# A change to a kernel

A Trainium2 kernel in Tile. Each change is traced through the code before it is run; then its result is given, and at the end why.

## The inputs

The reference program's inputs, by name, type and shape:

~~~text
x: float32 [16, 128, 256]
ctx_512: float32 [16, 128, 128]
itok_BxS2xS_0_7: int32 [16, 128, 128]
L0_attn_Wq: float32 [256, 256]
L0_attn_bq: float32 [256]
L0_attn_Wk: float32 [256, 256]
L0_attn_bk: float32 [256]
L0_attn_Wv: float32 [256, 256]
L0_attn_bv: float32 [256]
L0_attn_Wo: float32 [256, 256]
L0_attn_bo: float32 [256]
L0_xattn_proj_in: float32 [8, 512, 256]
L0_xattn_proj_out: float32 [8, 256, 512]
L0_ffn_weight: float32 [256, 256]
~~~

## The kernel

This version passes the check below.

~~~python
from contextlib import ExitStack
import concourse.bass as bass
import concourse.tile as tile
from concourse import mybir
from concourse.bass import ts
from concourse.masks import make_causal_mask, make_identity
from concourse._compat import with_exitstack
F32 = mybir.dt.float32
BF16 = mybir.dt.bfloat16
I32 = mybir.dt.int32
AF = mybir.ActivationFunctionType
ALU = mybir.AluOpType
AX = mybir.AxisListType
P = 128
MASKED = -1e30
TAKEN = -3e38
MAGIC = 12582912.0
@with_exitstack
def decoder_kernel(ctx: ExitStack, tc: tile.TileContext, i: dict, out: bass.AP):
    nc = tc.nc
    NB, S, D = 16, 128, 256
    NH, DH, TOPK = 16, 16, 32
    E, DFF = 8, 512
    TB = 4
    T = TB * S
    NT = NB // TB
    DC = D // P
    FC = DFF // P
    HG = 4
    NG = NH // HG
    VW = DH + 1
    SCALE = 1.0 / (DH ** 0.5)
    const = ctx.enter_context(tc.tile_pool(name="const", bufs=1))
    wts = ctx.enter_context(tc.tile_pool(name="wts", bufs=1))
    b1 = ctx.enter_context(tc.tile_pool(name="b1", bufs=1))
    b2 = ctx.enter_context(tc.tile_pool(name="b2", bufs=2))
    b3 = ctx.enter_context(tc.tile_pool(name="b3", bufs=3))
    b4 = ctx.enter_context(tc.tile_pool(name="b4", bufs=4))
    PS = bass.MemoryType.PSUM
    ps = ctx.enter_context(tc.tile_pool(name="ps", bufs=4, space=PS))
    psh = ctx.enter_context(tc.tile_pool(name="psh", bufs=2, space=PS))
    psacc = ctx.enter_context(tc.tile_pool(name="psacc", bufs=1, space=PS))
    def psum(name):
        return ps.tile([P, 512], F32, tag="ps", name=name)
    def load(t):
        xT = b1.tile([P, DC, T], F32, tag="xT", name=f"xT{t}")
        nc.sync.dma_start(xT, i["xT"][:, ts(t, T)].rearrange("(c p) s -> p c s", p=P))
        x = b2.tile([P, TB, D], F32, tag="x", name=f"x{t}")
        nc.sync.dma_start(x, i["x"][ts(t, T), :].rearrange("(b p) d -> p b d", p=P))
        return xT, x
    def load_gates(t):
        w = b2.tile([P, TB, S], F32, tag="ctx", name=f"ctx{t}")
        nc.sync.dma_start(w, i["ctx_512"][ts(t, TB)].rearrange("b k s -> k b s"))
        n = b2.tile([P, TB, S], I32, tag="tok", name=f"tok{t}")
        nc.sync.dma_start(n, i["itok"][ts(t, TB)].rearrange("b k s -> k b s"))
        return w, n
    def weight(name):
        w = wts.tile([P, DC, D], F32, tag=name, name=name)
        nc.sync.dma_start(w, i[name].rearrange("(c p) o -> p c o", p=P))
        return w
    wqT, wkT = weight("WqT"), weight("WkT")
    loaded = load(0)
    wvT = weight("WvT")
    bq = const.tile([P, DC], F32, name="bq")
    bk = const.tile([P, DC], F32, name="bk")
    nc.scalar.dma_start(bq, i["bq"])
    nc.scalar.dma_start(bk, i["bk"])
    bv = const.tile([P, D], F32, name="bv")
    bo = const.tile([P, D], F32, name="bo")
    nc.scalar.dma_start(bv, i["bv"].partition_broadcast(P))
    nc.scalar.dma_start(bo, i["bo"].partition_broadcast(P))
    woT = weight("WoT")
    gates = load_gates(0)
    hada = weight("hada")
    wf = weight("Wf")
    w_in = wts.tile([P, E, DC, DFF], F32, name="w_in")
    w_out = wts.tile([P, E, FC, D], F32, name="w_out")
    for e in range(E):
        nc.sync.dma_start(w_in[:, e], i["w_in"][e].rearrange("(c p) d -> p c d", p=P))
        nc.sync.dma_start(w_out[:, e], i["w_out"][e].rearrange("(c p) d -> p c d", p=P))
    ident = const.tile([P, P], F32, name="ident")
    make_identity(nc, ident)
    ident16 = const.tile([P, P], BF16, name="ident16")
    nc.vector.tensor_copy(ident16, ident)
    causal = const.tile([P, HG, S], BF16, name="causal")
    for j in range(HG):
        make_causal_mask(nc, causal[:, j], MASKED)
    ones = const.tile([P, P], F32, name="ones")
    nc.gpsimd.memset(ones, 1.0)
    eps = const.tile([P, 1], F32, name="eps")
    nc.gpsimd.memset(eps, 1e-5)
    rows = const.tile([P, 8], F32, name="rows")
    nc.gpsimd.memset(rows, 1.0)
    nc.gpsimd.affine_select(
        out=rows, in_=rows, compare_op=ALU.is_ge, fill=0.0, base=0, pattern=[[-DH, 8]], channel_multiplier=1
    )
    nc.gpsimd.affine_select(
        out=rows, in_=rows, compare_op=ALU.is_ge, fill=0.0, base=DH - 1, pattern=[[DH, 8]], channel_multiplier=-1
    )
    def transpose_chunks(dst, src, name):
        pt = psum(name)
        for c in range(DC):
            nc.tensor.transpose(pt[:, ts(c, P)], src[:, ts(c, P)], ident)
        nc.scalar.copy(dst, pt[:, :D].rearrange("p (c s) -> p c s", c=DC))
    def layernorm(dst, src, name):
        mv = b2.tile([P, TB, 2], F32, tag="mv", name=f"mv_{name}")
        for b in range(TB):
            st = b2.tile([P, 6], F32, tag="st", name=f"st_{name}_{b}")
            nc.vector.bn_stats(st, src[:, b])
            nc.vector.bn_aggr(mv[:, b], st)
        sd = b2.tile([P, TB], F32, tag="sd", name=f"sd_{name}")
        nc.scalar.activation(sd, mv[:, :, 1], AF.Sqrt, bias=eps)
        rstd = b2.tile([P, TB], F32, tag="rstd", name=f"rstd_{name}")
        nc.vector.reciprocal(rstd, sd)
        for b in range(TB):
            nc.vector.tensor_scalar(
                dst[:, b], src[:, b], mv[:, b, 0:1], rstd[:, b : b + 1], ALU.subtract, ALU.mult
            )
    def values(t, xT, x):
        v = b2.tile([P, TB, NH, VW], F32, tag="v", name=f"v{t}")
        nc.gpsimd.memset(v[:, :, :, DH:VW], 1.0)
        for b in range(TB):
            pv = psum(f"pv{t}_{b}")
            for c in range(DC):
                nc.tensor.matmul(pv[:, :D], xT[:, c, ts(b, S)], wvT[:, c], start=c == 0, stop=c == DC - 1)
            nc.vector.tensor_tensor(
                v[:, b, :, 0:DH],
                pv[:, :D].rearrange("p (h d) -> p h d", h=NH),
                bv.rearrange("p (h d) -> p h d", h=NH),
                ALU.add,
            )
            nc.gpsimd.tensor_tensor(x[:, b], x[:, b], bo, ALU.add)
        return v
    def queries_keys(t, c, xT):
        got = []
        for w, bias, tag in ((wqT, bq, "qT"), (wkT, bk, "kT")):
            pp = psum(f"p{tag}{t}_{c}")
            for cc in range(DC):
                nc.tensor.matmul(pp, w[:, cc, ts(c, P)], xT[:, cc], start=cc == 0, stop=cc == DC - 1)
            s = b2.tile([P, T], F32, tag=tag, name=f"{tag}{t}_{c}")
            nc.scalar.activation(s, pp, AF.Identity, bias=bias[:, c : c + 1])
            got.append(s)
        return got
    def attn_scores(n, qT, kT, g, b):
        qm = b2.tile([P, HG, S], F32, tag="qm", name=f"qm{n}")
        for j in range(HG):
            h = g % 2 * HG + j
            nc.scalar.mul(qm[:, j], qT[:, ts(b, S)], rows[:, h : h + 1])
        psc = psum(f"psc{n}")
        nc.tensor.matmul(psc, ident16, causal.rearrange("p h k -> p (h k)"), start=True, stop=False)
        for j in range(HG):
            nc.tensor.matmul(psc[:, ts(j, S)], qm[:, j], kT[:, ts(b, S)], start=False, stop=j == HG - 1)
        sc = b3.tile([P, HG, S], F32, tag="sc", name=f"sc{n}")
        nc.scalar.copy(sc.rearrange("p h k -> p (h k)"), psc)
        return sc
    def attn_weights(n, sc):
        wk = b2.tile([P, HG, S], F32, tag="wk", name=f"wk{n}")
        m8 = b2.tile([P, HG, TOPK], F32, tag="m8", name=f"m8{n}")
        nb = b2.tile([P, HG], F32, tag="nb", name=f"nb{n}")
        ex = b2.tile([P, HG, S], F32, tag="ex", name=f"ex{n}")
        for r in range(TOPK // 8):
            left = wk if r else sc
            for j in range(HG):
                nc.vector.max(m8[:, j, ts(r, 8)], left[:, j])
            if r == 0:
                nc.vector.tensor_scalar(nb, m8[:, :, 0], -SCALE, None, ALU.mult)
                for j in range(HG):
                    nc.scalar.activation(ex[:, j], sc[:, j], AF.Exp, bias=nb[:, j : j + 1], scale=SCALE)
            for j in range(HG):
                nc.vector.match_replace(wk[:, j], m8[:, j, ts(r, 8)], left[:, j], TAKEN)
        p = b2.tile([P, HG, S], F32, tag="p", name=f"p{n}")
        nc.vector.scalar_tensor_tensor(p, wk, TAKEN, ex, ALU.is_equal, ALU.mult)
        return p
    def attn_apply(n, p, v, o, g, b):
        ppt = psum(f"ppt{n}")
        for j in range(HG):
            nc.tensor.transpose(ppt[:, ts(j, S)], p[:, j], ident)
        pT = b2.tile([P, HG * S], F32, tag="pT", name=f"pT{n}")
        nc.scalar.copy(pT, ppt)
        pav = psum(f"pav{n}")
        av = pav[:, : HG * VW].rearrange("p (h d) -> p h d", h=HG)
        for j in range(HG):
            nc.tensor.matmul(av[:, j], pT[:, ts(j, S)], v[:, b, g * HG + j], start=True, stop=True)
        rd = b2.tile([P, HG], F32, tag="rd", name=f"rd{n}")
        nc.vector.reciprocal(rd, av[:, :, DH])
        nc.vector.tensor_tensor(
            o[:, b, ts(g, HG * DH)].rearrange("p (h d) -> p h d", h=HG),
            av[:, :, 0:DH],
            rd.unsqueeze(2).to_broadcast([P, HG, DH]),
            ALU.mult,
        )
    def attn_end(t, o, x, at):
        r = b1.tile([P, TB, D], F32, tag="r", name=f"r1_{t}")
        for b in range(TB):
            oT = b4.tile([P, DC, S], F32, tag="tT", name=f"oT{t}_{b}")
            transpose_chunks(oT, o[:, b], f"poT{t}_{b}")
            py = psum(f"py{t}_{b}")
            for c in range(DC):
                nc.tensor.matmul(py[:, :D], oT[:, c], woT[:, c], start=c == 0, stop=c == DC - 1)
            nc.vector.tensor_tensor(r[:, b], py[:, :D], x[:, b], ALU.add)
            if b % 2:
                yield LIGHT
        x1 = b1.tile([P, TB, D], F32, tag="x1", name=f"x1_{t}")
        layernorm(x1, r, f"a{t}")
        x1T = b1.tile([P, DC, T], F32, tag="x1T", name=f"x1T{t}")
        for b in range(TB):
            transpose_chunks(x1T[:, :, ts(b, S)], x1[:, b], f"px1{t}_{b}")
        at.update(x1=x1, x1T=x1T)
        yield LIGHT
    class Experts:
        def __init__(self, t, x1T, gates):
            self.t, self.x1T, (self.w, self.tok) = t, x1T, gates
            self.acc = psacc.tile([P, DC, T], F32, tag="acc", name=f"acc{t}")
            self.waiting = None
        def gate(self, e):
            m = b2.tile([P, TB, S], F32, tag="gm", name=f"gm{self.t}_{e}")
            nc.vector.scalar_tensor_tensor(m, self.tok, float(e), self.w, ALU.is_equal, ALU.mult)
            pg = psum(f"pg{self.t}_{e}")
            nc.tensor.matmul(pg, ones, m.rearrange("p b s -> p (b s)"), start=True, stop=True)
            g = b2.tile([P, T], F32, tag="gate", name=f"gate{self.t}_{e}")
            nc.scalar.copy(g, pg)
            return g
        def down(self):
            if self.waiting is None:
                return
            e, f, hg = self.waiting
            for c in range(DC):
                nc.tensor.matmul(
                    self.acc[:, c],
                    w_out[:, e, f, ts(c, P)],
                    hg,
                    start=(e, f) == (0, 0),
                    stop=(e, f) == (E - 1, FC - 1),
                )
            self.waiting = None
        def half(self, n):
            e = n // 2
            if n % 2 == 0:
                self.g = self.gate(e)
            for f in range(n % 2 * 2, n % 2 * 2 + 2):
                ph = psh.tile([P, T], F32, tag="ph", name=f"ph{self.t}_{e}_{f}")
                for c in range(DC):
                    nc.tensor.matmul(
                        ph, w_in[:, e, c, ts(f, P)], self.x1T[:, c], start=c == 0, stop=c == DC - 1
                    )
                hg = b3.tile([P, T], F32, tag="hg", name=f"hg{self.t}_{e}_{f}")
                nc.vector.scalar_tensor_tensor(hg, ph, 0.0, self.g, ALU.max, ALU.mult)
                self.down()
                self.waiting = (e, f, hg)
        def end(self):
            self.down()
            aT = b1.tile([P, DC, T], F32, tag="aT", name=f"aT{self.t}")
            for c in range(DC):
                nc.scalar.copy(aT[:, c], self.acc[:, c])
            return aT
    wfT = wts.tile([P, DC, D], F32, name="wfT")
    def ternary():
        for c in range(DC):
            s = b2.tile([P, 1], F32, tag="ws", name=f"ws{c}")
            nc.vector.tensor_reduce(s, wf[:, c], AX.X, ALU.add, apply_absolute_value=True)
            nc.vector.tensor_scalar(s, s, 1.0 / D, 1e-5, ALU.mult, ALU.max)
            rs = b2.tile([P, 1], F32, tag="wrs", name=f"wrs{c}")
            nc.vector.reciprocal(rs, s)
            up = b2.tile([P, D], F32, tag="q", name=f"wup{c}")
            nc.vector.tensor_scalar(up, wf[:, c], rs, 0.5, ALU.mult, ALU.is_gt)
            lo = b2.tile([P, D], F32, tag="xh", name=f"wlo{c}")
            nc.vector.tensor_scalar(lo, wf[:, c], rs, -0.5, ALU.mult, ALU.is_lt)
            nc.vector.tensor_tensor(up, up, lo, ALU.subtract)
            nc.vector.scalar_tensor_tensor(up, up, s, wf[:, c], ALU.mult, ALU.subtract)
            nc.vector.tensor_tensor(up, up, wf[:, c], ALU.add)
            transpose_chunks(wfT[:, :, ts(c, P)], up, f"pwf{c}")
    def quantize(xh, n):
        s = b2.tile([P, 1], F32, tag="qs", name=f"qs{n}")
        nc.vector.tensor_reduce(s, xh, AX.X, ALU.max, apply_absolute_value=True)
        nc.vector.tensor_scalar(s, s, 1e-5, 1.0 / 7.0, ALU.max, ALU.mult)
        rs = b2.tile([P, 1], F32, tag="qrs", name=f"qrs{n}")
        nc.vector.reciprocal(rs, s)
        q = b2.tile([P, D], F32, tag="q", name=f"q{n}")
        nc.vector.tensor_scalar(q, xh, rs, MAGIC, ALU.mult, ALU.add)
        nc.vector.tensor_scalar(q, q, MAGIC, 7.0, ALU.subtract, ALU.min)
        nc.vector.tensor_scalar(q, q, -8.0, s, ALU.max, ALU.mult)
        nc.gpsimd.tensor_tensor(q, q, xh, ALU.subtract)
        nc.gpsimd.tensor_tensor(q, q, xh, ALU.add)
        return q
    def ffn(t, aT, x1):
        r = b1.tile([P, TB, D], F32, tag="r", name=f"r2_{t}")
        for b in range(TB):
            pa = psum(f"pa{t}_{b}")
            for c in range(DC):
                nc.tensor.transpose(pa[:, ts(c, P)], aT[:, c, ts(b, S)], ident)
            nc.vector.tensor_tensor(r[:, b], pa[:, :D], x1[:, b], ALU.add)
        x2 = b1.tile([P, TB, D], F32, tag="x2", name=f"x2_{t}")
        layernorm(x2, r, f"e{t}")
        yield LIGHT
        y = b1.tile([P, TB, D], F32, tag="y", name=f"y{t}")
        for pair in (range(0, 2), range(2, 4)):
            q = {}
            for b in pair:
                x2T = b4.tile([P, DC, S], F32, tag="tT", name=f"x2T{t}_{b}")
                transpose_chunks(x2T, x2[:, b], f"px2{t}_{b}")
                ph = psum(f"pxh{t}_{b}")
                for c in range(DC):
                    nc.tensor.matmul(ph[:, :D], x2T[:, c], hada[:, c], start=c == 0, stop=c == DC - 1)
                xh = b2.tile([P, D], F32, tag="xh", name=f"xh{t}_{b}")
                nc.scalar.copy(xh, ph[:, :D])
                q[b] = quantize(xh, f"{t}_{b}")
            yield LIGHT
            for b in pair:
                qT = b4.tile([P, DC, S], F32, tag="tT", name=f"qT{t}_{b}")
                transpose_chunks(qT, q[b], f"pq2{t}_{b}")
                py = psum(f"pf{t}_{b}")
                for c in range(DC):
                    nc.tensor.matmul(py[:, :D], qT[:, c], wfT[:, c], start=c == 0, stop=c == DC - 1)
                nc.vector.tensor_tensor(x2[:, b], py[:, :D], x2[:, b], ALU.add)
            yield LIGHT
        layernorm(y, x2, f"f{t}")
        nc.sync.dma_start(out[ts(t, T), :].rearrange("(b p) d -> p b d", p=P), y)
        yield LIGHT
    LIGHT, HEAVY = 1, 4
    STEPS = (3 + 6) * LIGHT + 2 * E * HEAVY
    def rest(t, o, x, gates):
        at = {}
        yield from attn_end(t, o, x, at)
        experts = Experts(t, at["x1T"], gates)
        for n in range(2 * E):
            experts.half(n)
            yield HEAVY
        yield from ffn(t, experts.end(), at["x1"])
    PER_C = (NG // DC) * TB
    PER_T = DC * PER_C
    inputs, vals, qk, outs, scores, todo = {0: loaded}, {}, {}, {}, {}, {}
    token_gates = {0: gates}
    def project(k):
        t, c = divmod(k, DC)
        if t == NT:
            return
        qk[k] = queries_keys(t, c, inputs[t][0])
        if c == 0:
            vals[t] = values(t, *inputs[t])
        if c == DC - 1 and t + 1 < NT:
            inputs[t + 1] = load(t + 1)
            token_gates[t + 1] = load_gates(t + 1)
    def score(u):
        if u < NT * PER_T:
            g, b = divmod(u % PER_T, TB)
            scores[u] = attn_scores(u, *qk[u // PER_C], g, b)
    def apply(u, p):
        t, (g, b) = u // PER_T, divmod(u % PER_T, TB)
        attn_apply(u, p, vals[t], outs[t], g, b)
        if u % PER_T == PER_T - 1:
            todo[t] = rest(t, outs[t], inputs[t][1], token_gates[t])
    project(0)
    score(0)
    last = None
    done = 0
    for u in range(NT * PER_T):
        t, n = divmod(u, PER_T)
        if n == 0:
            outs[t] = b2.tile([P, TB, D], F32, tag="o", name=f"o{t}")
        if u % PER_C == PER_C - 2:
            project(u // PER_C + 1)
        score(u + 1)
        p = attn_weights(u, scores.pop(u))
        if last:
            apply(*last)
        last = (u, p)
        if t > 0:
            if n == 0:
                done = 0
            while done * PER_T < STEPS * (n + 1):
                done += next(todo[t - 1])
        elif n == PER_T - 1:
            ternary()
    apply(*last)
    for _ in todo[NT - 1]:
        pass
def kernel(**inputs):
    import numpy as np
    import concourse.bacc as bacc
    from concourse.bass_utils import run_bass_kernel_spmd
    a = {k: np.asarray(v) for k, v in inputs.items()}
    D, P_ = 256, 128
    x = a["x"].reshape(-1, D)
    h = np.array([[1.0]])
    while h.shape[0] < D:
        h = np.block([[h, h], [h, -h]])
    laid = {
        "x": x,
        "xT": x.T,
        "ctx_512": a["ctx_512"],
        "itok": a["itok_BxS2xS_0_7"],
        "WqT": a["L0_attn_Wq"].T,
        "WkT": a["L0_attn_Wk"].T,
        "WvT": a["L0_attn_Wv"].T,
        "WoT": a["L0_attn_Wo"].T,
        "bq": a["L0_attn_bq"].reshape(2, P_).T,
        "bk": a["L0_attn_bk"].reshape(2, P_).T,
        "bv": a["L0_attn_bv"],
        "bo": a["L0_attn_bo"],
        "w_in": a["L0_xattn_proj_in"].transpose(0, 2, 1),
        "w_out": a["L0_xattn_proj_out"].transpose(0, 2, 1),
        "Wf": a["L0_ffn_weight"],
        "hada": (h / np.sqrt(D)).astype(np.float32),
    }
    nc = bacc.Bacc("TRN2", target_bir_lowering=False, num_devices=1)
    arrays, args = {}, {}
    for name, v in laid.items():
        v = np.ascontiguousarray(v)
        arrays[f"in_{name}"] = v
        args[name] = nc.dram_tensor(f"in_{name}", v.shape, mybir.dt.from_np(v.dtype), kind="ExternalInput").ap()
    out = nc.dram_tensor("out_y", x.shape, F32, kind="ExternalOutput").ap()
    with tile.TileContext(nc) as tc:
        decoder_kernel(tc, args, out)
    r = run_bass_kernel_spmd(nc, [arrays], core_ids=[0])
    return r.results[0]["out_y"].reshape(a["x"].shape)
~~~

## The check

Each version is built for the chip and then run in the instruction-level simulator with its race detector on. The run must end, and the outputs must be finite and agree with the reference within bounds. A version can fail by a data race, a semaphore race, a deadlock, NaN or inf, wrong values, a read of memory that it has not written, or a refusal by the build. The simulator fills memory that was never written with NaN and refuses most reads of bytes that still belong to an earlier tile. Tile gives a tile its slot at its first write; tiles of one tag take their slots in the order in which the code first writes them, while other ready work may be reordered; a deadlock over slots is found when the kernel is built. The race detector takes semaphore waits and drains, with what follows from them, as order. Queue order serves between TensorE's matmuls and transposes, except in the row-tile case below; on another engine it does not order a compute instruction's write after an earlier compute instruction's read, whatever the distance. It also counts as data races, when nothing orders them, two engines on one PSUM bank and 32-partition quadrant, reads included; two matmuls from different row tiles of one tiling mode into one bank and quadrant; and two Pool instructions in which different Q7 cores both read or both write the same 16 partitions, the cores being counted from each operand's start partition. A wait on an engine's compute instruction covers its earlier compute instructions. Most reads of SBUF or PSUM bytes last written under another tensor's name are refused, padding included.

## Change 1, to the kernel above

~~~diff
--- before.py
+++ after.py
@@ -3,7 +3,7 @@
 import concourse.tile as tile
 from concourse import mybir
 from concourse.bass import ts
-from concourse.masks import make_causal_mask, make_identity
+from concourse.masks import make_identity
 from concourse._compat import with_exitstack
 F32 = mybir.dt.float32
 BF16 = mybir.dt.bfloat16
@@ -15,35 +15,35 @@
 MASKED = -1e30
 TAKEN = -3e38
 MAGIC = 12582912.0
+def view(ap, offset, dims):
+    return bass.AP(ap.tensor, ap.offset + offset, [ap.ap[0], *dims])
 @with_exitstack
 def decoder_kernel(ctx: ExitStack, tc: tile.TileContext, i: dict, out: bass.AP):
     nc = tc.nc
     NB, S, D = 16, 128, 256
     NH, DH, TOPK = 16, 16, 32
     E, DFF = 8, 512
-    TB = 4
+    TB = 2
     T = TB * S
     NT = NB // TB
     DC = D // P
     FC = DFF // P
-    HG = 4
-    NG = NH // HG
-    VW = DH + 1
+    HC = NH // DC
+    NQ = S // 16
     SCALE = 1.0 / (DH ** 0.5)
     const = ctx.enter_context(tc.tile_pool(name="const", bufs=1))
     wts = ctx.enter_context(tc.tile_pool(name="wts", bufs=1))
     b1 = ctx.enter_context(tc.tile_pool(name="b1", bufs=1))
     b2 = ctx.enter_context(tc.tile_pool(name="b2", bufs=2))
     b3 = ctx.enter_context(tc.tile_pool(name="b3", bufs=3))
-    b4 = ctx.enter_context(tc.tile_pool(name="b4", bufs=4))
     PS = bass.MemoryType.PSUM
     ps = ctx.enter_context(tc.tile_pool(name="ps", bufs=4, space=PS))
     psh = ctx.enter_context(tc.tile_pool(name="psh", bufs=2, space=PS))
-    psacc = ctx.enter_context(tc.tile_pool(name="psacc", bufs=1, space=PS))
-    def psum(name):
-        return ps.tile([P, 512], F32, tag="ps", name=name)
+    pso = ctx.enter_context(tc.tile_pool(name="pso", bufs=2, space=PS))
+    def psum(name, dtype=F32):
+        return ps.tile([P, 512], dtype, tag="ps", name=name)
     def load(t):
-        xT = b1.tile([P, DC, T], F32, tag="xT", name=f"xT{t}")
+        xT = b2.tile([P, DC, T], F32, tag="xT", name=f"xT{t}")
         nc.sync.dma_start(xT, i["xT"][:, ts(t, T)].rearrange("(c p) s -> p c s", p=P))
         x = b2.tile([P, TB, D], F32, tag="x", name=f"x{t}")
         nc.sync.dma_start(x, i["x"][ts(t, T), :].rearrange("(b p) d -> p b d", p=P))
@@ -71,7 +71,8 @@
     nc.scalar.dma_start(bo, i["bo"].partition_broadcast(P))
     woT = weight("WoT")
     gates = load_gates(0)
-    hada = weight("hada")
+    hada = wts.tile([P, P], F32, name="hada")
+    nc.sync.dma_start(hada, i["hada"][0:P, 0:P])
     wf = weight("Wf")
     w_in = wts.tile([P, E, DC, DFF], F32, name="w_in")
     w_out = wts.tile([P, E, FC, D], F32, name="w_out")
@@ -82,178 +83,231 @@
     make_identity(nc, ident)
     ident16 = const.tile([P, P], BF16, name="ident16")
     nc.vector.tensor_copy(ident16, ident)
-    causal = const.tile([P, HG, S], BF16, name="causal")
-    for j in range(HG):
-        make_causal_mask(nc, causal[:, j], MASKED)
-    ones = const.tile([P, P], F32, name="ones")
-    nc.gpsimd.memset(ones, 1.0)
-    eps = const.tile([P, 1], F32, name="eps")
-    nc.gpsimd.memset(eps, 1e-5)
-    rows = const.tile([P, 8], F32, name="rows")
-    nc.gpsimd.memset(rows, 1.0)
+    cm8 = const.tile([P, HC, 16], F32, name="cm8")
+    nc.gpsimd.memset(cm8, 0.0)
     nc.gpsimd.affine_select(
-        out=rows, in_=rows, compare_op=ALU.is_ge, fill=0.0, base=0, pattern=[[-DH, 8]], channel_multiplier=1
+        out=cm8, in_=cm8, compare_op=ALU.is_ge, fill=MASKED, base=0, pattern=[[-16, HC], [-1, 16]], channel_multiplier=1
     )
     nc.gpsimd.affine_select(
-        out=rows, in_=rows, compare_op=ALU.is_ge, fill=0.0, base=DH - 1, pattern=[[DH, 8]], channel_multiplier=-1
+        out=cm8, in_=cm8, compare_op=ALU.is_ge, fill=0.0, base=0, pattern=[[-16, HC], [0, 16]], channel_multiplier=1
     )
-    def transpose_chunks(dst, src, name):
-        pt = psum(name)
-        for c in range(DC):
-            nc.tensor.transpose(pt[:, ts(c, P)], src[:, ts(c, P)], ident)
-        nc.scalar.copy(dst, pt[:, :D].rearrange("p (c s) -> p c s", c=DC))
+    cmask = const.tile([P, 16], F32, name="cmask")
+    nc.vector.tensor_reduce(cmask, cm8.rearrange("p h k -> p k h"), AX.X, ALU.add)
+    def zeroed(shape, n, name):
+        got = []
+        for k in range(n):
+            z = const.tile(shape, F32, name=f"{name}{k}")
+            nc.any.memset(z, 0.0)
+            got.append(z)
+        return got
+    qblks = zeroed([P, TB, NQ, HC, 16], 2, "qblk")
+    vms = zeroed([P, NH, 64], 2 * TB, "vm")
+    wks = zeroed([P, 768], 3, "wk")
+    exs = zeroed([P, 768], 2, "ex")
+    pTs = zeroed([P, HC, S], 2, "pT")
+    def room(n):
+        return 64 * n if n < 4 else 256 + 128 * (n - 4)
+    def keys(n):
+        return slice(room(n), room(n) + 16 * (n + 1))
     def layernorm(dst, src, name):
         mv = b2.tile([P, TB, 2], F32, tag="mv", name=f"mv_{name}")
         for b in range(TB):
             st = b2.tile([P, 6], F32, tag="st", name=f"st_{name}_{b}")
             nc.vector.bn_stats(st, src[:, b])
             nc.vector.bn_aggr(mv[:, b], st)
-        sd = b2.tile([P, TB], F32, tag="sd", name=f"sd_{name}")
-        nc.scalar.activation(sd, mv[:, :, 1], AF.Sqrt, bias=eps)
+        var = b2.tile([P, TB], F32, tag="var", name=f"var_{name}")
+        nc.gpsimd.tensor_scalar(var, mv[:, :, 1], 1e-5, None, ALU.add)
         rstd = b2.tile([P, TB], F32, tag="rstd", name=f"rstd_{name}")
-        nc.vector.reciprocal(rstd, sd)
+        nc.scalar.activation(rstd, var, AF.Ln)
+        nc.scalar.activation(rstd, rstd, AF.Exp, scale=-0.5)
+        nc.gpsimd.tensor_tensor(var, var, rstd, ALU.mult)
+        nc.gpsimd.tensor_tensor(var, var, rstd, ALU.mult)
+        nc.gpsimd.tensor_scalar(var, var, -0.5, 1.5, ALU.mult, ALU.add)
+        nc.gpsimd.tensor_tensor(rstd, rstd, var, ALU.mult)
         for b in range(TB):
             nc.vector.tensor_scalar(
                 dst[:, b], src[:, b], mv[:, b, 0:1], rstd[:, b : b + 1], ALU.subtract, ALU.mult
             )
+    def queries_keys(t, c, xT):
+        pp = psum(f"pqk{t}_{c}").rearrange("p (w s) -> p w s", w=2)
+        for j, w in enumerate((wqT, wkT)):
+            for cc in range(DC):
+                nc.tensor.matmul(
+                    pp[:, j], w[:, cc, ts(c, P)], xT[:, cc], start=cc == 0, stop=cc == DC - 1
+                )
+        qT = b2.tile([P, TB, S], F32, tag="qT", name=f"qT{t}_{c}")
+        nc.scalar.activation(
+            qT, pp[:, 0].rearrange("p (b s) -> p b s", b=TB), AF.Identity, bias=bq[:, c : c + 1]
+        )
+        kT = b3.tile([P, TB, S], F32, tag="kT", name=f"kT{t}_{c}")
+        nc.scalar.activation(
+            kT, pp[:, 1].rearrange("p (b s) -> p b s", b=TB), AF.Identity, bias=bk[:, c : c + 1]
+        )
+        qblk = qblks[(t * DC + c) % len(qblks)]
+        for h in range(HC):
+            nc.sync.dma_start(
+                qblk[ts(h, DH), :, :, h].rearrange("p b m q -> p (b m) q"),
+                qT[ts(h, DH)].rearrange("p b (m q) -> p (b m) q", q=16),
+            )
+        return qblk, kT
     def values(t, xT, x):
-        v = b2.tile([P, TB, NH, VW], F32, tag="v", name=f"v{t}")
-        nc.gpsimd.memset(v[:, :, :, DH:VW], 1.0)
         for b in range(TB):
             pv = psum(f"pv{t}_{b}")
             for c in range(DC):
                 nc.tensor.matmul(pv[:, :D], xT[:, c, ts(b, S)], wvT[:, c], start=c == 0, stop=c == DC - 1)
+            vm = vms[(t * TB + b) % len(vms)]
             nc.vector.tensor_tensor(
-                v[:, b, :, 0:DH],
-                pv[:, :D].rearrange("p (h d) -> p h d", h=NH),
-                bv.rearrange("p (h d) -> p h d", h=NH),
+                view(vm, 0, [[256, 4], [80, 4], [1, DH]]),
+                pv[:, :D].rearrange("p (g h d) -> p g h d", g=4, h=4),
+                bv.rearrange("p (g h d) -> p g h d", g=4, h=4),
                 ALU.add,
             )
             nc.gpsimd.tensor_tensor(x[:, b], x[:, b], bo, ALU.add)
-        return v
-    def queries_keys(t, c, xT):
-        got = []
-        for w, bias, tag in ((wqT, bq, "qT"), (wkT, bk, "kT")):
-            pp = psum(f"p{tag}{t}_{c}")
-            for cc in range(DC):
-                nc.tensor.matmul(pp, w[:, cc, ts(c, P)], xT[:, cc], start=cc == 0, stop=cc == DC - 1)
-            s = b2.tile([P, T], F32, tag=tag, name=f"{tag}{t}_{c}")
-            nc.scalar.activation(s, pp, AF.Identity, bias=bias[:, c : c + 1])
-            got.append(s)
-        return got
-    def attn_scores(n, qT, kT, g, b):
-        qm = b2.tile([P, HG, S], F32, tag="qm", name=f"qm{n}")
-        for j in range(HG):
-            h = g % 2 * HG + j
-            nc.scalar.mul(qm[:, j], qT[:, ts(b, S)], rows[:, h : h + 1])
-        psc = psum(f"psc{n}")
-        nc.tensor.matmul(psc, ident16, causal.rearrange("p h k -> p (h k)"), start=True, stop=False)
-        for j in range(HG):
-            nc.tensor.matmul(psc[:, ts(j, S)], qm[:, j], kT[:, ts(b, S)], start=False, stop=j == HG - 1)
-        sc = b3.tile([P, HG, S], F32, tag="sc", name=f"sc{n}")
-        nc.scalar.copy(sc.rearrange("p h k -> p (h k)"), psc)
+    def attn_scores(n, qblk, kT, b):
+        hi, lo = psum(f"psh{n}"), psum(f"psl{n}")
+        for m in range(NQ):
+            dst = hi[:, ts(m - 4, 128)] if m >= 4 else lo[:, ts(m, 64)]
+            nc.tensor.matmul(
+                dst, qblk[:, b, m].rearrange("p h q -> p (h q)"), kT[:, b, : 128 if m >= 4 else 64], start=True, stop=True
+            )
+        sc = b3.tile([P, 768], F32, tag="sc", name=f"sc{n}")
+        nc.scalar.copy(sc[:, 256:768], hi)
+        nc.scalar.copy(sc[:, 0:256], lo[:, :256])
+        for start, step in ((0, 80), (320, 144)):
+            d = view(sc, start, [[step, 4], [1, 16]])
+            nc.gpsimd.tensor_tensor(d, d, cmask.unsqueeze(1).to_broadcast([P, 4, 16]), ALU.add)
         return sc
     def attn_weights(n, sc):
-        wk = b2.tile([P, HG, S], F32, tag="wk", name=f"wk{n}")
-        m8 = b2.tile([P, HG, TOPK], F32, tag="m8", name=f"m8{n}")
-        nb = b2.tile([P, HG], F32, tag="nb", name=f"nb{n}")
-        ex = b2.tile([P, HG, S], F32, tag="ex", name=f"ex{n}")
+        wk, ex = wks[n % len(wks)], exs[n % len(exs)]
+        m8 = b2.tile([P, NQ, TOPK], F32, tag="m8", name=f"m8{n}")
+        nb = b2.tile([P, NQ], F32, tag="nb", name=f"nb{n}")
+        z = b2.tile([P, NQ], F32, tag="z", name=f"z{n}")
         for r in range(TOPK // 8):
             left = wk if r else sc
-            for j in range(HG):
-                nc.vector.max(m8[:, j, ts(r, 8)], left[:, j])
+            for m in range(0 if r == 0 else 2, NQ):
+                nc.vector.max(m8[:, m, ts(r, 8)], left[:, keys(m)])
             if r == 0:
                 nc.vector.tensor_scalar(nb, m8[:, :, 0], -SCALE, None, ALU.mult)
-                for j in range(HG):
-                    nc.scalar.activation(ex[:, j], sc[:, j], AF.Exp, bias=nb[:, j : j + 1], scale=SCALE)
-            for j in range(HG):
-                nc.vector.match_replace(wk[:, j], m8[:, j, ts(r, 8)], left[:, j], TAKEN)
-        p = b2.tile([P, HG, S], F32, tag="p", name=f"p{n}")
-        nc.vector.scalar_tensor_tensor(p, wk, TAKEN, ex, ALU.is_equal, ALU.mult)
-        return p
-    def attn_apply(n, p, v, o, g, b):
-        ppt = psum(f"ppt{n}")
-        for j in range(HG):
-            nc.tensor.transpose(ppt[:, ts(j, S)], p[:, j], ident)
-        pT = b2.tile([P, HG * S], F32, tag="pT", name=f"pT{n}")
-        nc.scalar.copy(pT, ppt)
-        pav = psum(f"pav{n}")
-        av = pav[:, : HG * VW].rearrange("p (h d) -> p h d", h=HG)
-        for j in range(HG):
-            nc.tensor.matmul(av[:, j], pT[:, ts(j, S)], v[:, b, g * HG + j], start=True, stop=True)
-        rd = b2.tile([P, HG], F32, tag="rd", name=f"rd{n}")
-        nc.vector.reciprocal(rd, av[:, :, DH])
-        nc.vector.tensor_tensor(
-            o[:, b, ts(g, HG * DH)].rearrange("p (h d) -> p h d", h=HG),
-            av[:, :, 0:DH],
-            rd.unsqueeze(2).to_broadcast([P, HG, DH]),
+                for m in range(2):
+                    nc.scalar.activation(
+                        ex[:, keys(m)], sc[:, keys(m)], AF.Exp, bias=nb[:, m : m + 1], scale=SCALE,
+                        accum_out=z[:, m : m + 1],
+                    )
+            for m in range(2, NQ):
+                nc.vector.match_replace(wk[:, keys(m)], m8[:, m, ts(r, 8)], left[:, keys(m)], TAKEN)
+        d8 = b2.tile([P, NQ - 2, TOPK], F32, tag="d8", name=f"d8{n}")
+        nc.gpsimd.tensor_tensor(
+            d8, m8[:, 2:], m8[:, 2:, 0:1].to_broadcast([P, NQ - 2, TOPK]), ALU.subtract
+        )
+        nc.scalar.activation(d8, d8, AF.Exp, scale=SCALE)
+        nc.vector.tensor_reduce(z[:, 2:], d8, AX.X, ALU.add)
+        lz = b2.tile([P, NQ - 2], F32, tag="lz", name=f"lz{n}")
+        nc.scalar.activation(lz, z[:, 2:], AF.Ln)
+        nc.vector.tensor_tensor(nb[:, 2:], nb[:, 2:], lz, ALU.subtract)
+        for m in range(2, NQ):
+            nc.scalar.activation(
+                ex[:, keys(m)], sc[:, keys(m)], AF.Exp, bias=nb[:, m : m + 1], scale=SCALE
+            )
+        rz = b2.tile([P, 2], F32, tag="rz", name=f"rz{n}")
+        nc.vector.reciprocal(rz, z[:, 0:2])
+        nc.gpsimd.tensor_tensor(
+            wk[:, 0:128].rearrange("p (m k) -> p m k", m=2),
+            ex[:, 0:128].rearrange("p (m k) -> p m k", m=2),
+            rz.unsqueeze(2).to_broadcast([P, 2, 64]),
             ALU.mult,
         )
-    def attn_end(t, o, x, at):
+        nc.gpsimd.tensor_scalar(wk[:, 128:768], wk[:, 128:768], TAKEN, None, ALU.is_equal)
+        nc.gpsimd.tensor_tensor(wk[:, 128:768], wk[:, 128:768], ex[:, 128:768], ALU.mult)
+        return wk
+    def attn_apply(n, p, vm, oT, c, b):
+        hi, lo = psum(f"pth{n}"), psum(f"ptl{n}")
+        for m in range(4):
+            nc.tensor.transpose(lo[0:64, ts(m, P)], p[:, room(m) : room(m) + 64], ident)
+        for m in range(4, NQ):
+            nc.tensor.transpose(hi[:, ts(m - 4, P)], p[:, room(m) : room(m) + 128], ident)
+        pT = pTs[n % len(pTs)]
+        nc.scalar.copy(
+            view(pT[0:64], 0, [[16, 4], [S, HC], [1, 16]]),
+            lo[0:64].rearrange("p (m h q) -> p m h q", m=4, h=HC),
+        )
+        nc.scalar.copy(
+            view(pT, 64, [[16, 4], [S, HC], [1, 16]]), hi.rearrange("p (m h q) -> p m h q", m=4, h=HC)
+        )
+        av = psum(f"pav{n}")
+        for k in range(4):
+            for g in range(2):
+                h = 4 * g + k
+                nc.tensor.matmul(
+                    av[ts(g, 64), :S], vm[:, c * HC + h], pT[:, h], start=k == 0, stop=k == 3
+                )
+        nc.scalar.copy(oT[:, c, ts(b, S)], av[:, :S])
+    def attn_end(t, oT, x, at):
         r = b1.tile([P, TB, D], F32, tag="r", name=f"r1_{t}")
-        for b in range(TB):
-            oT = b4.tile([P, DC, S], F32, tag="tT", name=f"oT{t}_{b}")
-            transpose_chunks(oT, o[:, b], f"poT{t}_{b}")
-            py = psum(f"py{t}_{b}")
-            for c in range(DC):
-                nc.tensor.matmul(py[:, :D], oT[:, c], woT[:, c], start=c == 0, stop=c == DC - 1)
-            nc.vector.tensor_tensor(r[:, b], py[:, :D], x[:, b], ALU.add)
-            if b % 2:
-                yield LIGHT
-        x1 = b1.tile([P, TB, D], F32, tag="x1", name=f"x1_{t}")
+        py = psum(f"py{t}").rearrange("p (b d) -> p b d", b=TB)
+        for b in range(TB):
+            for c in range(DC):
+                nc.tensor.matmul(py[:, b], oT[:, c, ts(b, S)], woT[:, c], start=c == 0, stop=c == DC - 1)
+        nc.vector.tensor_tensor(r, py, x, ALU.add)
+        yield LIGHT
+        x1 = b2.tile([P, TB, D], F32, tag="x1", name=f"x1_{t}")
         layernorm(x1, r, f"a{t}")
-        x1T = b1.tile([P, DC, T], F32, tag="x1T", name=f"x1T{t}")
-        for b in range(TB):
-            transpose_chunks(x1T[:, :, ts(b, S)], x1[:, b], f"px1{t}_{b}")
+        x1T = b2.tile([P, DC, T], F32, tag="x1T", name=f"x1T{t}")
+        pt = psum(f"px1{t}")
+        for b in range(TB):
+            for c in range(DC):
+                nc.tensor.transpose(pt[:, ts(c * TB + b, P)], x1[:, b, ts(c, P)], ident)
+        nc.scalar.copy(x1T.rearrange("p c s -> p (c s)"), pt)
         at.update(x1=x1, x1T=x1T)
         yield LIGHT
-    class Experts:
-        def __init__(self, t, x1T, gates):
-            self.t, self.x1T, (self.w, self.tok) = t, x1T, gates
-            self.acc = psacc.tile([P, DC, T], F32, tag="acc", name=f"acc{t}")
-            self.waiting = None
-        def gate(self, e):
-            m = b2.tile([P, TB, S], F32, tag="gm", name=f"gm{self.t}_{e}")
-            nc.vector.scalar_tensor_tensor(m, self.tok, float(e), self.w, ALU.is_equal, ALU.mult)
-            pg = psum(f"pg{self.t}_{e}")
-            nc.tensor.matmul(pg, ones, m.rearrange("p b s -> p (b s)"), start=True, stop=True)
-            g = b2.tile([P, T], F32, tag="gate", name=f"gate{self.t}_{e}")
-            nc.scalar.copy(g, pg)
-            return g
-        def down(self):
-            if self.waiting is None:
-                return
-            e, f, hg = self.waiting
-            for c in range(DC):
-                nc.tensor.matmul(
-                    self.acc[:, c],
-                    w_out[:, e, f, ts(c, P)],
-                    hg,
-                    start=(e, f) == (0, 0),
-                    stop=(e, f) == (E - 1, FC - 1),
+    def token_gates(t, w, tok):
+        tf = b1.tile([P, TB, S], F32, tag="tf", name=f"tf{t}")
+        nc.gpsimd.tensor_copy(tf, tok)
+        pg = psum(f"pg{t}")
+        for b in range(TB):
+            nc.tensor.transpose(pg[:, ts(b, S)], w[:, b], ident)
+            nc.tensor.transpose(pg[:, ts(TB + b, S)], tf[:, b], ident)
+        wt = b1.tile([P, 2, TB, S], F32, tag="wt", name=f"wt{t}")
+        nc.scalar.copy(wt.rearrange("p a b s -> p (a b s)"), pg)
+        gate = b2.tile([P, TB, E], F32, tag="gate", name=f"gate{t}")
+        for b in range(TB):
+            for e in range(E):
+                junk = b2.tile([P, S], F32, tag="junk", name=f"junk{t}_{b}_{e}")
+                nc.vector.scalar_tensor_tensor(
+                    junk, wt[:, 1, b], float(e), wt[:, 0, b], ALU.is_equal, ALU.mult,
+                    accum_out=gate[:, b, e : e + 1],
                 )
-            self.waiting = None
-        def half(self, n):
-            e = n // 2
-            if n % 2 == 0:
-                self.g = self.gate(e)
-            for f in range(n % 2 * 2, n % 2 * 2 + 2):
-                ph = psh.tile([P, T], F32, tag="ph", name=f"ph{self.t}_{e}_{f}")
-                for c in range(DC):
+        return gate
+    def experts(t, x1, x1T, gate, at):
+        acc = b2.tile([P, TB, D], F32, tag="acc", name=f"acc{t}")
+        def down(e, hT):
+            po = pso.tile([P, TB, D], F32, tag="po", name=f"po{t}_{e}")
+            for b in range(TB):
+                for f in range(FC):
                     nc.tensor.matmul(
-                        ph, w_in[:, e, c, ts(f, P)], self.x1T[:, c], start=c == 0, stop=c == DC - 1
+                        po[:, b], hT[:, f, ts(b, S)], w_out[:, e, f], start=f == 0, stop=f == FC - 1
                     )
-                hg = b3.tile([P, T], F32, tag="hg", name=f"hg{self.t}_{e}_{f}")
-                nc.vector.scalar_tensor_tensor(hg, ph, 0.0, self.g, ALU.max, ALU.mult)
-                self.down()
-                self.waiting = (e, f, hg)
-        def end(self):
-            self.down()
-            aT = b1.tile([P, DC, T], F32, tag="aT", name=f"aT{self.t}")
-            for c in range(DC):
-                nc.scalar.copy(aT[:, c], self.acc[:, c])
-            return aT
-    wfT = wts.tile([P, DC, D], F32, name="wfT")
+                nc.vector.scalar_tensor_tensor(
+                    acc[:, b], po[:, b], gate[:, b, e : e + 1], (acc if e else x1)[:, b], ALU.mult, ALU.add
+                )
+        waiting = None
+        for e in range(E):
+            hT = b2.tile([P, FC, T], F32, tag="hT", name=f"hT{t}_{e}")
+            for k in range(FC // 2):
+                ph = psh.tile([P, 2, T], F32, tag="ph", name=f"ph{t}_{e}_{k}")
+                for f in range(2):
+                    for c in range(DC):
+                        nc.tensor.matmul(
+                            ph[:, f], w_in[:, e, c, ts(2 * k + f, P)], x1T[:, c], start=c == 0, stop=c == DC - 1
+                        )
+                nc.scalar.activation(hT[:, ts(k, 2)], ph, AF.Relu)
+            if waiting:
+                down(*waiting)
+            waiting = (e, hT)
+            yield HEAVY
+        down(*waiting)
+        at.update(acc=acc)
+    wfT = wts.tile([P, DC, D], BF16, name="wfT")
+    wfs = wts.tile([P, D], F32, name="wfs")
     def ternary():
         for c in range(DC):
             s = b2.tile([P, 1], F32, tag="ws", name=f"ws{c}")
@@ -261,94 +315,97 @@
             nc.vector.tensor_scalar(s, s, 1.0 / D, 1e-5, ALU.mult, ALU.max)
             rs = b2.tile([P, 1], F32, tag="wrs", name=f"wrs{c}")
             nc.vector.reciprocal(rs, s)
-            up = b2.tile([P, D], F32, tag="q", name=f"wup{c}")
+            up = b1.tile([P, D], F32, tag="t1", name=f"wup{c}")
             nc.vector.tensor_scalar(up, wf[:, c], rs, 0.5, ALU.mult, ALU.is_gt)
-            lo = b2.tile([P, D], F32, tag="xh", name=f"wlo{c}")
+            lo = b1.tile([P, D], F32, tag="t2", name=f"wlo{c}")
             nc.vector.tensor_scalar(lo, wf[:, c], rs, -0.5, ALU.mult, ALU.is_lt)
-            nc.vector.tensor_tensor(up, up, lo, ALU.subtract)
-            nc.vector.scalar_tensor_tensor(up, up, s, wf[:, c], ALU.mult, ALU.subtract)
-            nc.vector.tensor_tensor(up, up, wf[:, c], ALU.add)
-            transpose_chunks(wfT[:, :, ts(c, P)], up, f"pwf{c}")
-    def quantize(xh, n):
-        s = b2.tile([P, 1], F32, tag="qs", name=f"qs{n}")
+            tern = b1.tile([P, D], BF16, tag="tern", name=f"tern{c}")
+            nc.vector.tensor_tensor(tern, up, lo, ALU.subtract)
+            pt = psum(f"pwf{c}", BF16)
+            for k in range(DC):
+                nc.tensor.transpose(pt[:, ts(k, P)], tern[:, ts(k, P)], ident16)
+            nc.scalar.copy(wfT[:, :, ts(c, P)], pt[:, :D].rearrange("p (c s) -> p c s", c=DC))
+            pw = psum(f"pws{c}")
+            nc.tensor.matmul(pw[:, :P], s.to_broadcast([P, P]), ident, start=True, stop=True)
+            nc.scalar.copy(wfs[:, ts(c, P)], pw[:, :P])
+    def ffn(t, acc):
+        x2 = b1.tile([P, TB, D], F32, tag="x2", name=f"x2_{t}")
+        layernorm(x2, acc, f"e{t}")
+        sd = b1.tile([P, TB, DC, P], F32, tag="t1", name=f"sd{t}")
+        for c, op in enumerate((ALU.add, ALU.subtract)):
+            nc.gpsimd.tensor_tensor(sd[:, :, c], x2[:, :, 0:P], x2[:, :, P:D], op)
+        yield LIGHT
+        pt = psum(f"psd{t}")
+        for b in range(TB):
+            for c in range(DC):
+                nc.tensor.transpose(pt[:, ts(b * DC + c, P)], sd[:, b, c], ident)
+        sdT = b1.tile([P, TB, DC, P], F32, tag="t2", name=f"sdT{t}")
+        nc.scalar.copy(sdT.rearrange("p b c s -> p (b c s)"), pt)
+        px = psum(f"pxh{t}")
+        for b in range(TB):
+            for c in range(DC):
+                nc.tensor.matmul(px[:, ts(b * DC + c, P)], sdT[:, b, c], hada, start=True, stop=True)
+        xh = b1.tile([P, TB, D], F32, tag="xh", name=f"xh{t}")
+        nc.scalar.copy(xh.rearrange("p b d -> p (b d)"), px)
+        yield LIGHT
+        s = b2.tile([P, TB], F32, tag="qs", name=f"qs{t}")
         nc.vector.tensor_reduce(s, xh, AX.X, ALU.max, apply_absolute_value=True)
         nc.vector.tensor_scalar(s, s, 1e-5, 1.0 / 7.0, ALU.max, ALU.mult)
-        rs = b2.tile([P, 1], F32, tag="qrs", name=f"qrs{n}")
+        rs = b2.tile([P, TB], F32, tag="qrs", name=f"qrs{t}")
         nc.vector.reciprocal(rs, s)
-        q = b2.tile([P, D], F32, tag="q", name=f"q{n}")
-        nc.vector.tensor_scalar(q, xh, rs, MAGIC, ALU.mult, ALU.add)
+        q = b1.tile([P, TB, D], F32, tag="t1", name=f"q{t}")
+        for b in range(TB):
+            nc.vector.tensor_scalar(q[:, b], xh[:, b], rs[:, b : b + 1], MAGIC, ALU.mult, ALU.add)
         nc.vector.tensor_scalar(q, q, MAGIC, 7.0, ALU.subtract, ALU.min)
-        nc.vector.tensor_scalar(q, q, -8.0, s, ALU.max, ALU.mult)
-        nc.gpsimd.tensor_tensor(q, q, xh, ALU.subtract)
-        nc.gpsimd.tensor_tensor(q, q, xh, ALU.add)
-        return q
-    def ffn(t, aT, x1):
-        r = b1.tile([P, TB, D], F32, tag="r", name=f"r2_{t}")
-        for b in range(TB):
-            pa = psum(f"pa{t}_{b}")
-            for c in range(DC):
-                nc.tensor.transpose(pa[:, ts(c, P)], aT[:, c, ts(b, S)], ident)
-            nc.vector.tensor_tensor(r[:, b], pa[:, :D], x1[:, b], ALU.add)
-        x2 = b1.tile([P, TB, D], F32, tag="x2", name=f"x2_{t}")
-        layernorm(x2, r, f"e{t}")
-        yield LIGHT
-        y = b1.tile([P, TB, D], F32, tag="y", name=f"y{t}")
-        for pair in (range(0, 2), range(2, 4)):
-            q = {}
-            for b in pair:
-                x2T = b4.tile([P, DC, S], F32, tag="tT", name=f"x2T{t}_{b}")
-                transpose_chunks(x2T, x2[:, b], f"px2{t}_{b}")
-                ph = psum(f"pxh{t}_{b}")
-                for c in range(DC):
-                    nc.tensor.matmul(ph[:, :D], x2T[:, c], hada[:, c], start=c == 0, stop=c == DC - 1)
-                xh = b2.tile([P, D], F32, tag="xh", name=f"xh{t}_{b}")
-                nc.scalar.copy(xh, ph[:, :D])
-                q[b] = quantize(xh, f"{t}_{b}")
-            yield LIGHT
-            for b in pair:
-                qT = b4.tile([P, DC, S], F32, tag="tT", name=f"qT{t}_{b}")
-                transpose_chunks(qT, q[b], f"pq2{t}_{b}")
-                py = psum(f"pf{t}_{b}")
-                for c in range(DC):
-                    nc.tensor.matmul(py[:, :D], qT[:, c], wfT[:, c], start=c == 0, stop=c == DC - 1)
-                nc.vector.tensor_tensor(x2[:, b], py[:, :D], x2[:, b], ALU.add)
-            yield LIGHT
+        qi = b1.tile([P, TB, D], BF16, tag="qi", name=f"qi{t}")
+        nc.vector.tensor_scalar(qi, q, -8.0, None, ALU.max)
+        yield LIGHT
+        pq = psum(f"pq{t}", BF16)
+        for b in range(TB):
+            for c in range(DC):
+                nc.tensor.transpose(pq[:, ts(b * DC + c, P)], qi[:, b, ts(c, P)], ident16)
+        qT = b1.tile([P, TB, DC, P], BF16, tag="qiT", name=f"qiT{t}")
+        nc.scalar.copy(qT.rearrange("p b c s -> p (b c s)"), pq)
+        pf = psum(f"pf{t}").rearrange("p (b d) -> p b d", b=TB)
+        y = b1.tile([P, TB, D], F32, tag="t2", name=f"y{t}")
+        for b in range(TB):
+            for c in range(DC):
+                nc.tensor.matmul(pf[:, b], qT[:, b, c], wfT[:, c], start=c == 0, stop=c == DC - 1)
+            nc.vector.scalar_tensor_tensor(y[:, b], pf[:, b], s[:, b : b + 1], wfs, ALU.mult, ALU.mult)
+        nc.gpsimd.tensor_tensor(x2, y, x2, ALU.add)
+        yield LIGHT
         layernorm(y, x2, f"f{t}")
         nc.sync.dma_start(out[ts(t, T), :].rearrange("(b p) d -> p b d", p=P), y)
         yield LIGHT
-    LIGHT, HEAVY = 1, 4
-    STEPS = (3 + 6) * LIGHT + 2 * E * HEAVY
-    def rest(t, o, x, gates):
+    LIGHT, HEAVY = 1, 6
+    STEPS = (2 + 5) * LIGHT + E * HEAVY
+    def rest(t, oT, x, gate_inputs):
         at = {}
-        yield from attn_end(t, o, x, at)
-        experts = Experts(t, at["x1T"], gates)
-        for n in range(2 * E):
-            experts.half(n)
-            yield HEAVY
-        yield from ffn(t, experts.end(), at["x1"])
-    PER_C = (NG // DC) * TB
-    PER_T = DC * PER_C
-    inputs, vals, qk, outs, scores, todo = {0: loaded}, {}, {}, {}, {}, {}
-    token_gates = {0: gates}
+        yield from attn_end(t, oT, x, at)
+        gate = token_gates(t, *gate_inputs)
+        yield from experts(t, at["x1"], at["x1T"], gate, at)
+        yield from ffn(t, at["acc"])
+    PER_T = DC * TB
+    inputs, qk, outs, scores, todo = {0: loaded}, {}, {}, {}, {}
+    gate_inputs = {0: gates}
     def project(k):
         t, c = divmod(k, DC)
         if t == NT:
             return
         qk[k] = queries_keys(t, c, inputs[t][0])
         if c == 0:
-            vals[t] = values(t, *inputs[t])
+            values(t, *inputs[t])
         if c == DC - 1 and t + 1 < NT:
             inputs[t + 1] = load(t + 1)
-            token_gates[t + 1] = load_gates(t + 1)
+            gate_inputs[t + 1] = load_gates(t + 1)
     def score(u):
         if u < NT * PER_T:
-            g, b = divmod(u % PER_T, TB)
-            scores[u] = attn_scores(u, *qk[u // PER_C], g, b)
+            scores[u] = attn_scores(u, *qk[u // TB], u % TB)
     def apply(u, p):
-        t, (g, b) = u // PER_T, divmod(u % PER_T, TB)
-        attn_apply(u, p, vals[t], outs[t], g, b)
+        t, (c, b) = u // PER_T, divmod(u % PER_T, TB)
+        attn_apply(u, p, vms[(t * TB + b) % len(vms)], outs[t], c, b)
         if u % PER_T == PER_T - 1:
-            todo[t] = rest(t, outs[t], inputs[t][1], token_gates[t])
+            todo[t] = rest(t, outs[t], inputs[t][1], gate_inputs[t])
     project(0)
     score(0)
     last = None
@@ -356,9 +413,9 @@
     for u in range(NT * PER_T):
         t, n = divmod(u, PER_T)
         if n == 0:
-            outs[t] = b2.tile([P, TB, D], F32, tag="o", name=f"o{t}")
-        if u % PER_C == PER_C - 2:
-            project(u // PER_C + 1)
+            outs[t] = b2.tile([P, DC, T], F32, tag="oT", name=f"oT{t}")
+        if u % TB == 0:
+            project(u // TB + 1)
         score(u + 1)
         p = attn_weights(u, scores.pop(u))
         if last:
~~~

### Trace

**Step 1. The diff, hunk by hunk.**
- Imports: `make_causal_mask` goes; `view` builds an AP by hand from partition step plus given free dims.
- Constants: `TB` 4→2, so T=256, NT=8; `HC`=8, `NQ`=8. Pools: `b4` and `psacc` go, `pso` (2 banks) comes; `xT` moves to two buffers.
- `hada` becomes the [128,128] corner.
- Masks: `cm8`, `cmask`; zeroed persistent tiles `qblks`, `vms`, `wks`, `exs`, `pTs`; `room`, `keys`.
- `layernorm`: Sqrt and reciprocal become Ln, Exp and a Newton step on Pool.
- `queries_keys`: one bank for q and k, then eight DMAs into `qblk`. `values` writes a spread `vm`.
- Attention: packed rows of 768, 8 heads × 16 queries on the partitions.
- Experts: gates per token, output token-major in `po`, accumulated in `acc`.
- `ternary` and `ffn`: bf16 integers, separate scales `wfs`, tags `t1`/`t2`.
- Driver: PER_T=4, new STEPS, `project` at `u % TB == 0`.

**Step 2. Space.** PSUM: ps 4 + psh 2 + pso 2 = 8 banks. `ph` [2,256] and `po` [2,256] fp32 are 2048 bytes each.
SBUF per partition, padded to 32:
- const: 3456 plus qblk 16384, vm 16384, wk 9216, ex 6144, pT 8192 = 59776.
- wts: 8192+512+2048+65536+1024+1024 = 78336.
- b1: r 2048, tf 1024, wt 2048, x2 2048, t1 2048, t2 2048, tern 512, xh 2048, qi 1024, qiT 1024 = 15872.
- b2: 6144 (inputs) +2944 (attention) +8192 (oT, x1, x1T, acc) +4672 (gate, junk, hT) +256 (small) = 22208, twice 44416.
- b3: (1024+3072)×3 = 12288.

The sum is 210688. The Trainium skill's SBUF page gives about 208 KiB usable, so about 2,100 bytes remain. It fits, narrowly.

**Step 3. Do the zeroed tiles share one slot?** `z = const.tile(shape, F32, name=f"{name}{k}")` carries no tag in a bufs=1 pool. A default tag taken from the variable `z` would fold 13 tiles into one slot and the build would deadlock. Elsewhere every loop tile with a varying name also gets an explicit tag, as in `tag="xT", name=f"xT{t}"`, which suggests the given name is the default tag. `weight` passes both though equal, so the point is not wholly settled by printed lines.

**Step 4. Causal mask.** After the first select, column (h,k) is MASKED where p−16h−k<0; the second resets p<16h to 0. MASKED remains only for 0≤p−16h<k, exactly the row's own head. The sum over h gives −1e30 for k>q, else 0. Diagonal block starts room(m)+16m: 0,80,160,240, then 320,464,608,752. These are `((0, 80), (320, 144))`; the last ends at 768.

**Step 5. Scores.** `qblk[ts(h, DH), :, :, h]` fills only head h's slot on its partitions; other bytes are memset zeros. Strides b=1024 and m=128 merge into (b m), as do 128 and 16 in `qT`. With m=0, output column block 0:64 of `lo`; m=3, 192:256; m=4, `hi` 0:128; m=7, 384:512. Both copies read only written columns. Each matmul is its own start/stop group, so clearing bits costs nothing.

**Step 6. Weights.** For m=0 and 1 there are 16 and 32 keys, so top-32 keeps all; `z` comes from `accum_out` and `rz` normalises. For m≥2 every query has at least 33 valid keys. Are unwritten m8 entries read? `m8[:, 2:]` is read, whose four rounds are written, and `m8[:, :, 0]` is written at r=0. Pads of `wk` and `ex`: zero initially; `is_equal` gives 0, product 0, so they stay zero through slot reuse. exp(SCALE·sc − SCALE·max − ln z) is the softmax; masked entries give 0, not NaN.

**Step 7. Apply.** `lo[0:64]` gets four [64,128] transposes and only those partitions are read. pT queries 0..63 on partitions 64..127 keep their zeros. `vm`: head 4g+k sits at 256g+80k, i.e. slot 64(4g+k) plus column 16k; maximum 1023 of 1024. Four k accumulate into 64 rows, so row g·64+16k+d is h·16+d. The two open groups interleave in one bank: g=0 on partitions 0–63, g=1 on 64–127. The PSUM page makes the clear per bank × quadrant, so neither loses its bits. K is 128 throughout, so no different row tiles arise.

**Step 8. Reuse in the driver.** u=2: project(2) rewrites qblks[0] after score(0) and score(1) were written. values(t+2) comes at u=4t+6, the last apply of t at u=4t+4. At u=4t+4 load(t+2) wants x[t]'s slot, freed by `attn_end(t)` later in that iteration; the qblk DMAs it needs are issued before this load, so no cycle forms. Yields: 2+8·6+5=55=STEPS; n=3 ends at exactly 55. Last trip u=30: project(16) returns.

**Step 9. Experts.** The gate is nonnegative or not, no matter: it now multiplies after Relu and the linear down projection, the same sum. pg holds w at 0:256, tokens at 256:512, as `wt[:,0]`, `wt[:,1]`. `accum_out` on `scalar_tensor_tensor` must sum over k; the skill does not detail that instruction's reduction. hT holds e and e−1; down(e−1) is issued before hT(e+1). Groups within `po` are sequential.

**Step 10. ffn.** [a,b]·H256 = [(a+b)H, (a−b)H], matched by `sd` and `hada`. Integers −8..7 and ternary −1..1 are exact in bf16. `wfs[m,n]`=Σ s[k]·ident[k,n]=s[n]. The bf16 transposes write bf16 PSUM in contiguous even runs at 4-byte starts, which the PSUM page makes safe. ACT reads of bf16 PSUM are legal. `t1` goes sd→q after the transposes; `t2` goes sdT→y after the matmuls. wfs precedes ffn(0), since `ternary` runs at u=3.

**Step 11. Engines.** Pool touches only SBUF: `sc`, `wk`, `var`, `sd`, all from partition 0. `pf[:, b]` is read by DVE while PE goes on to b=1; Tile serialises the same bank. Newton: r(1.5−0.5·v·r²) is right.

**Step 12. Weighing.** No place led to a failure. The residual doubts are the default tag, the two `accum_out` forms and the about 2,100 spare bytes. The riskiest new access is the full-height read of pT and wk pads, closed by `nc.any.memset(z, 0.0)`. The forecast is a pass.

Verdict before the run: it passes the check (chance of passing: 77 in 100).

### Result

The version passed the check.

## Why change 1 passed

A near version was refused by the build:

~~~text
ValueError: I-323: Engine Pool is invalid for TensorScalarPtr instruction. Must be DVE. A scalar_tensor_tensor runs only on the Vector engine (DVE), and the compiler refuses the program. Use nc.vector.scalar_tensor_tensor
  line 464, in kernel: decoder_kernel(tc, args, out)
  line 414, in decoder_kernel: p = attn_weights(u, scores.pop(u))
  line 212, in attn_weights: nc.gpsimd.scalar_tensor_tensor(
~~~

From that version to this one (the hunks that bear on the fault; 6 others are left out):

~~~diff
--- before.py
+++ after.py
@@ -210,7 +217,6 @@
             ALU.mult,
         )
-        nc.gpsimd.scalar_tensor_tensor(
-            wk[:, 128:768], wk[:, 128:768], TAKEN, ex[:, 128:768], ALU.is_equal, ALU.mult
-        )
+        nc.gpsimd.tensor_scalar(wk[:, 128:768], wk[:, 128:768], TAKEN, None, ALU.is_equal)
+        nc.gpsimd.tensor_tensor(wk[:, 128:768], wk[:, 128:768], ex[:, 128:768], ALU.mult)
         return wk
     def attn_apply(n, p, vm, oT, c, b):
~~~

The easiest break was the masking product on Pool in `attn_weights`. It has to keep the weights where `wk` equals `TAKEN` and multiply them by `ex`. The near version did this with one `nc.gpsimd.scalar_tensor_tensor(`, and the build refused it: "Engine Pool is invalid for TensorScalarPtr instruction. Must be DVE."

The deciding rule comes from that message: a scalar_tensor_tensor runs only on the Vector engine.

This version splits the work into `nc.gpsimd.tensor_scalar(wk[:, 128:768], wk[:, 128:768], TAKEN, None, ALU.is_equal)` and a `nc.gpsimd.tensor_tensor` with `ALU.mult`. The first leaves 1 or 0 and the second multiplies by `ex`, so the values are the same and both forms build. The remaining `scalar_tensor_tensor` calls, for `junk`, `acc` and `y`, are on `nc.vector`.

The numbers hold too. Pads of `wk` and `ex` start at zero through `nc.any.memset(z, 0.0)`, and the product keeps the `wk` pads at zero when a buffer returns. The refused build gave no program, so what Pool would do with that instruction is not run.

On a chip. No chip run of this version is shown, and a pass in the simulator leaves that open.

The trace in hindsight. The forecast was right. Steps 6 and 7 decided the values: pads, normaliser, head slots and quadrants all recount.

Step 11 left the real risk open: "Pool touches only SBUF" checks memory and partitions, not whether Pool accepts each instruction, the near version's fault. Its list also omits `x`, `x2`, `tf`, `d8`, `rstd` and `cm8`, all in SBUF too.

Step 8 is false in "Last trip u=30": the loop has 32 trips and ends at u=31; u=30 is the last trip that calls `project`, and that call returns at once.

The sums recount: 210688 bytes, about 2,100 spare, and 55 as the sum of the yielded weights (from 15 yields). Step 3 rested on a guess about default tags. The pass settles that the 13 zeroed tiles do not collide in one slot, that both `accum_out` forms work in the simulator, and that the space suffices.

To carry over. When a change moves elementwise work to Pool, check that Pool accepts the instruction form itself as well as its operands' memory: by the message, scalar_tensor_tensor is Vector-only, while the split tensor_scalar and tensor_tensor built and passed here.
